# A change to a kernel

A Trainium2 kernel in Tile. Each change is traced through the code before it is run; then its result is given, and at the end why.

## The inputs

From the reference program:

~~~python
kernel_name = 'mk_adj_resnorm_d4_adj_256_d8f031'
~~~

The reference program's inputs, by name, type and shape:

~~~text
x: float32 [32, 512, 256]
adj: float32 [32, 512, 512]
L0_gnn_eps: float32 [1]
L0_gnn_W1: float32 [256, 512]
L0_gnn_b1: float32 [512]
L0_gnn_W2: float32 [512, 256]
L0_gnn_b2: float32 [256]
L1_gnn_W: float32 [256, 256]
L1_gnn_b: float32 [256]
L1_gnn_alpha: float32 []
L2_gnn_W_rel: float32 [256, 256]
L2_gnn_b_rel: float32 [256]
L2_gnn_W_root: float32 [256, 256]
L2_gnn_ln_gamma: float32 [256]
L2_gnn_ln_beta: float32 [256]
L3_gnn_epsilon: float32 []
L3_gnn_W1: float32 [256, 1024]
L3_gnn_b1: float32 [1024]
L3_gnn_rms_weight: float32 [1024]
L3_gnn_W2: float32 [1024, 256]
L3_gnn_b2: float32 [256]
~~~

## The kernel

This version passes the check below.

~~~python
from contextlib import ExitStack
from dataclasses import dataclass, field
import concourse.bass as bass
import concourse.tile as tile
from concourse import mybir
from concourse.masks import make_identity
from concourse._compat import with_exitstack
F32 = mybir.dt.float32
AF = mybir.ActivationFunctionType
ALU = mybir.AluOpType
P = 128
LN_EPS = 1e-5
RMS_EPS = 1e-6
def span(ap):
    n = 1
    for d in ap.shape[1:]:
        n *= d
    return n
def in_psum(x):
    return isinstance(x, Part) and x.room.pool.psum
def matmul_time(n):
    return (0.223 if n <= 128 else 0.003 + n * 0.00167), 0.163
def flip_time(n):
    return 0.001 + n * 0.00085, 0.163
def vector_time(n):
    return 0.06 + n * 0.00106, 0.085
def stats_time(n):
    return 0.095 + n * 0.00092, 0.082
def scalar_time(n):
    return 0.19 + n * 0.00078, 0.1
def gpsimd_time(n):
    return 0.15 + n * 0.0024, 0.05
def power_time(n):
    return 0.37 + n * 0.158, 0.04
def move_time(kbytes):
    return kbytes / 370, 2.8
def spread_time():
    return 0.6, 6.0
HAND = dict(tensor=0.25, vector=0.13, scalar=0.13, gpsimd=0.18, sync=0.2)
RULES = [
    (period, pace, last, near)
    for period, pace in ((30, 1), (60, 1), (76, 1), (76, 2), (84, 2), (90, 3), (1000, 1))
    for last in (20,)
    for near in (0, 1, 2, 4, 8)
]
class Pool:
    def __init__(self, tiles, grain, spare, psum):
        self.tiles, self.grain, self.spare, self.psum = tiles, grain, spare, psum
        self.clear()
    def clear(self):
        self.rooms = [None] * len(self.tiles)
    def free(self):
        return sorted(
            (0.0 if r is None else r.until, i)
            for i, r in enumerate(self.rooms)
            if r is None or not r.left
        )
class Room:
    def __init__(self, pool):
        self.pool = pool
        self.uses = 0
        self.clear()
    def clear(self):
        self.index = None
        self.left = self.uses
        self.until = 0.0
class Part:
    def __init__(self, room, model=None, steps=()):
        self.room, self.steps = room, steps
        self.model = room.pool.tiles[0] if model is None else model
        self.shape = self.model.shape
    def then(self, step):
        return Part(self.room, step(self.model), (*self.steps, step))
    def __getitem__(self, i):
        return self.then(lambda v: v[i])
    def shaped(self, *shape):
        n = 1
        for d in shape:
            n *= d
        names = "abcd"[: len(shape)]
        kw = dict(zip(names, shape))
        return self.then(
            lambda v: v[:, 0:n].rearrange(f"p ({' '.join(names)}) -> p {' '.join(names)}", **kw)
        )
    def strided(self, offset, *dims):
        return self.then(
            lambda v: bass.AP(
                tensor=v.tensor, offset=v.offset + offset, ap=[list(v.ap[0]), *map(list, dims)]
            )
        )
    def spread(self, *shape):
        return self.then(lambda v: v.to_broadcast(list(shape)))
    def place(self):
        v = self.room.pool.tiles[self.room.index]
        for step in self.steps:
            v = step(v)
        return v
@dataclass
class Op:
    graph: int
    rank: tuple
    ways: dict
    port: set
    rooms: list = field(default_factory=list)
    behind: int = 0
    then: list = field(default_factory=list)
    start: float = 0.0
    way: str = ""
class Plan:
    def __init__(self, nc, flight):
        self.nc = nc
        self.flight = flight
        self.ops = []
        self.graph = 0
        self.writer, self.readers = {}, {}
    def grains(self, x):
        part = isinstance(x, Part)
        key, ap = (x.room, x.model) if part else (x.tensor.name, x)
        grain = x.room.pool.grain if part else P
        starts = [ap.offset]
        dims = list(ap.ap)[1:]
        for step, n in dims[:-1]:
            starts = [s + step * i for s in starts for i in range(n)] if step else starts
        step, n = dims[-1]
        return {
            (key, g)
            for s in starts
            for g in range(s // grain, (s + step * (n - 1)) // grain + 1)
        }
    def add(self, ways, out, ins, ordered=None, port=()):
        me = len(self.ops)
        op = Op(self.graph, (self.graph, me), ways, port)
        self.ops.append(op)
        before, results = set(), set()
        writes = self.grains(out) if out is not None else set()
        if ordered is not None:
            writes = writes | {(ordered, "order")}
        reads = set().union(*(self.grains(x) for x in ins)) if ins else set()
        for g in reads:
            if g in self.writer:
                results.add(self.writer[g])
        for g in reads - writes:
            self.readers.setdefault(g, []).append(me)
        for g in writes:
            if g in self.writer:
                before.add(self.writer[g])
            before.update(self.readers.pop(g, ()))
            self.writer[g] = me
        before = (before | results) - {me}
        for i in before:
            self.ops[i].then.append((me, i in results))
        op.behind = len(before)
        for x in (out, *ins):
            if isinstance(x, Part) and x.room not in op.rooms:
                op.rooms.append(x.room)
                x.room.uses += 1
    def do(self, out, *ways, ordered=None):
        ins = []
        port = set()
        for e, method, _, args, kw in ways:
            tiles = [x for x in (*args, *kw.values()) if isinstance(x, (bass.AP, Part))]
            ins += tiles
            if e == "gpsimd" and kw.get("op") != ALU.pow or e == "vector" and not (
                method.startswith("bn_") or any(in_psum(x) for x in tiles)
            ):
                port.add(e)
        def issue(engine, method, args, kw):
            def put(x):
                return x.place() if isinstance(x, Part) else x
            getattr(getattr(self.nc, engine), method)(
                put(out), *(put(x) for x in args), **{k: put(x) for k, x in kw.items()}
            )
        self.add(
            {
                e: (times, lambda e=e, m=method, args=args, kw=kw: issue(e, m, args, kw))
                for e, method, times, args, kw in ways
            },
            out, ins, ordered, port,
        )
    def move(self, engine, out, src, times, inward=True):
        def issue():
            getattr(self.nc, engine).dma_start(
                *(x.place() if isinstance(x, Part) else x for x in (out, src))
            )
        self.add({engine: (times, issue)}, out if inward else None, [] if inward else [src])
    def needs(self, pace, near):
        work, need = {}, []
        dist=[20.0]*len(self.ops)
        for op in self.ops:
            t = op.ways.get("tensor")
            need.append(work.get(op.graph, 0.0) * pace if t else 1e3)
            if t:
                work[op.graph] = work.get(op.graph, 0.0) + t[0][0]
        for i in range(len(self.ops) - 1, -1, -1):
            op = self.ops[i]
            cost = min(sum(w[0]) for w in op.ways.values()) + 0.1
            for n, _ in op.then:
                if self.ops[n].graph == op.graph:
                    need[i] = min(need[i], need[n] - cost)
                    if "tensor" in self.ops[n].ways: dist[i]=0.0
                    else: dist[i]=min(dist[i], dist[n]+cost)
        for i, op in enumerate(self.ops):
            if "tensor" not in op.ways:
                need[i] += near * min(dist[i],20)
        return need
    def best(self):
        rule = min(RULES, key=lambda rule: self.order(*rule)[0])
        return self.order(*rule)[1]
    def order(self, period, pace, last, near):
        final = max(op.graph for op in self.ops) - self.flight + 1
        rank = [
            (min(op.graph, final) * period + max(op.graph - final, 0) * last + need, i)
            for i, (op, need) in enumerate(zip(self.ops, self.needs(pace, near)))
        ]
        behind = [op.behind for op in self.ops]
        ready = [dict.fromkeys(op.ways, 0.0) for op in self.ops]
        left = {}
        for op in self.ops:
            left[op.graph] = left.get(op.graph, 0) + 1
            for r in op.rooms:
                r.clear()
                r.pool.clear()
        free = dict.fromkeys(("tensor", "vector", "scalar", "gpsimd", "sync"), 0.0)
        oldest, port = 0, 0.0
        can_start = {i for i, n in enumerate(behind) if not n}
        done = []
        while can_start:
            while oldest in left and not left[oldest]:
                oldest += 1
            room_at = {}
            def rooms_free(op):
                count = {}
                for r in op.rooms:
                    if r.index is None:
                        count[r.pool] = count.get(r.pool, 0) + 1
                at = 0.0
                for pool, n in count.items():
                    if pool not in room_at:
                        room_at[pool] = pool.free()
                    n += pool.spare[min(op.graph - oldest, len(pool.spare) - 1)]
                    if op.graph - oldest >= self.flight or n > len(room_at[pool]):
                        return None
                    at = max(at, room_at[pool][n - 1][0])
                return at
            best = {}
            for i in can_start:
                op = self.ops[i]
                wait = rooms_free(op)
                if wait is None:
                    continue
                at = {
                    e: max(free[e], wait, ready[i][e], port if e in op.port else 0.0)
                    for e in op.ways
                }
                way = min(at, key=lambda e: at[e] + sum(op.ways[e][0]))
                best.setdefault(way, []).append((at[way], rank[i], i))
            if not best:
                return 1e12, None
            t, engine = min((min(c)[0], e) for e, c in best.items())
            _, _, i = min((r, s, i) for s, r, i in best[engine] if s <= t + 1e-6)
            op = self.ops[i]
            op.start, op.way = t, engine
            busy, tail = op.ways[engine][0]
            free[engine] = t + busy
            if engine in op.port:
                port = t + busy + tail
            for r in op.rooms:
                if r.index is None:
                    r.index = r.pool.free()[0][1]
                    r.pool.rooms[r.index] = r
                r.left -= 1
                r.until = max(r.until, t + busy + tail + 0.1)
            left[op.graph] -= 1
            for n, result in op.then:
                behind[n] -= 1
                for e in ready[n]:
                    if e != engine or e != "tensor" and result:
                        ready[n][e] = max(ready[n][e], t + busy + tail + HAND[e])
                if not behind[n]:
                    can_start.add(n)
            can_start.remove(i)
            done.append(op)
        return max(op.start for op in done), done
@with_exitstack
def tile_gnn_stack(ctx: ExitStack, tc: tile.TileContext, a: dict, out: bass.AP):
    nc = tc.nc
    B, N, D = a["x"].shape
    NC = N // P
    DC = D // P
    HID0 = a["L0_gnn_W1"].shape[1]
    HID3 = a["L3_gnn_W1"].shape[1]
    FC0 = HID0 // P
    FC3 = HID3 // P
    HC = NC // 2
    TH = N // 2
    FH = FC3 // 2
    FLIGHT, ROOMS, SMALL = 3, 34, 12
    const = ctx.enter_context(tc.tile_pool(name="const", bufs=1))
    work = ctx.enter_context(tc.tile_pool(name="work", bufs=1))
    psum = ctx.enter_context(tc.tile_pool(name="psum", bufs=1, space=bass.MemoryType.PSUM))
    plan = Plan(nc, FLIGHT)
    def pool(kind, name, n, size, grain, spare):
        return Pool(
            [kind.tile([P, size], F32, tag=f"{name}{i}", name=f"{name}{i}") for i in range(n)],
            grain, spare, kind is psum,
        )
    banks = pool(psum, "ps", 8, N, N, (0, 2, 2))
    rooms = pool(work, "room", ROOMS, NC * D, P, (0, 6, 10))
    smalls = pool(work, "few", SMALL, 64, 4, (0, 2, 4))
    def vector(method, n, *args, **kw):
        return "vector", method, vector_time(n), args, kw
    def gpsimd(method, n, *args, **kw):
        return "gpsimd", method, gpsimd_time(n), args, kw
    def scalar(func, n, x, **kw):
        return "scalar", "activation", scalar_time(n), (x,), dict(func=func, **kw)
    def mm(o, lhsT, rhs, first, last):
        kw = dict(start=first, stop=last, skip_group_check=True)
        way = "tensor", "matmul", matmul_time(rhs.shape[-1]), (lhsT, rhs), kw
        plan.do(o, way, ordered=o.room)
    def flip(o, x):
        plan.do(o, ("tensor", "transpose", flip_time(P), (x, ident), {}), ordered=o.room)
    def act(o, x, func, **kw):
        plan.do(o, scalar(func, span(o), x, **kw))
    def copy(o, x):
        plan.do(o, scalar(AF.Copy, span(o), x), vector("tensor_copy", span(o), x))
    def both(method, o, x, y, engines):
        plan.do(o, *(e(method, span(o), x, y) for e in engines))
    def add(o, x, y, *engines):
        both("tensor_add", o, x, y, engines or (vector,))
    def sub(o, x, y, *engines):
        both("tensor_sub", o, x, y, engines or (vector,))
    def mul(o, x, y):
        both("tensor_mul", o, x, y, (vector,))
    def ts(o, x, s1, s2, op0, op1=None):
        kw = dict(op0=op0) if op1 is None else dict(op0=op0, op1=op1)
        plan.do(o, vector("tensor_scalar", span(o), x, s1, s2, **kw))
    def stt(o, x, s, y, op0, op1):
        plan.do(o, vector("scalar_tensor_tensor", span(o), x, s, y, op0=op0, op1=op1))
    def inv_sqrt(o, x):
        n = span(o)
        plan.do(
            o, ("gpsimd", "tensor_tensor", power_time(n), (x, mhalf[:, 0:n]), dict(op=ALU.pow))
        )
    def room(*shape):
        return Part(Room(rooms)).shaped(*shape)
    def small(*shape):
        return Part(Room(smalls)).shaped(*shape)
    def bank(*shape):
        return Part(Room(banks)).shaped(*shape)
    def tok():
        return room(NC, D)
    def half(t, h):
        return t[:, h * HC : (h + 1) * HC]
    class Wide:
        def __init__(self, n):
            self.n = n
            self.rooms = [room(2, N) for _ in range(n // 2)]
        def chunk(self, f):
            return self.rooms[f // 2][:, f % 2, :]
        def pair(self, f):
            return self.rooms[f // 2]
    def constant(name, shape):
        return const.tile(shape, F32, tag=name, name=name)
    def row(name):
        v = a[name]
        t = constant(name, [P, v.shape[0]])
        plan.move("scalar", t, v.partition_broadcast(P), spread_time())
        return t
    def col(name):
        v = a[name]
        t = constant(name + "_c", [P, v.shape[0] // P])
        plan.move("scalar", t, v.rearrange("(c p) -> p c", p=P), spread_time())
        return t
    def weight(name):
        w = a[name]
        t = constant(name, [P, w.shape[0] // P, w.shape[1]])
        size = w.shape[0] * w.shape[1] / 256
        plan.move("sync", t, w.rearrange("(c p) f -> p c f", p=P), move_time(size))
        return t
    ctx.enter_context(nc.allow_non_contiguous_dma(reason="small vectors, once"))
    ident = constant("ident", [P, P])
    make_identity(nc, ident)
    ones = constant("ones", [P, 1])
    nc.vector.memset(ones, 1.0)
    mhalf = constant("mhalf", [P, 2 * NC])
    nc.vector.memset(mhalf, -0.5)
    def seven(x, y, z, product, take, put):
        product("m1", x, True)
        t1 = take(x, 0, 0, 0)
        product("m5", z, True)
        t5 = take(z, 1, 1, 1)
        product("m2", y, True)
        put(y, t1, 0, 0)
        product("m6", x, False)
        t6 = take(x, 0, 1, 2)
        product("m3", z, False)
        put(z, t6, 0, 1)
        product("m7", x, False)
        put(x, t5, 1, 1)
        product("m4", x, False)
        put(x, None, 1, 0)
    def left_sums(left, a21, s):
        sub(s[2], left["m1"], a21, vector, gpsimd)
        add(s[0], a21, left["m4"], vector, gpsimd)
        sub(s[1], s[0], left["m1"], vector, gpsimd)
        sub(s[3], left["m2"], s[1], vector, gpsimd)
        left.update(m5=s[0], m6=s[1], m7=s[2], m3=s[3])
    def right_sums(b11, b12, b21, b22, t):
        sub(t[0], b12, b11)
        sub(t[1], b22, t[0])
        sub(t[2], b22, b12, vector, gpsimd)
        sub(t[3], b21, t[1], vector, gpsimd)
        return dict(m1=b11, m2=b21, m3=b22, m4=t[3], m5=t[0], m6=t[1], m7=t[2])
    def weight_sums(name, a11, a12, a21, a22):
        t = constant(name, [P, 3, *a11.shape[1:]])
        left = dict(m1=a11, m2=a12, m4=a22)
        left_sums(left, a21, (a21, *(t[:, i] for i in range(3))))
        return left
    class Adjacency:
        def __init__(self, b):
            self.halves = [room(HC, N) for _ in range(2)]
            for m in range(NC):
                chunk = self.halves[m // HC][:, m % HC, :]
                plan.move("sync", chunk, a["adj"][b][:, m, :], move_time(P * N / 256))
            a11, a12, a21, a22 = (
                self.halves[j][:, :, i * TH : (i + 1) * TH] for i in range(2) for j in range(2)
            )
            self.left = dict(m1=a11, m2=a12, m4=a22)
            self.a21 = a21
        def sums(self):
            with_diagonal, others = room(HC, 2, TH), room(2, HC, TH)
            s1, s3 = (with_diagonal[:, :, i, :] for i in range(2))
            s2, s4 = (others[:, i] for i in range(2))
            left_sums(self.left, self.a21, (s1, s2, s3, s4))
            self.loops = [
                *(self.halves[j].strided(j * TH, (N + P, HC), (1, P)) for j in range(2)),
                with_diagonal.strided(0, (N + P, HC), (TH, 2), (1, P)),
            ]
            kept = room(4 * HC, P)
            self.plain = [
                kept[:, 0:HC], kept[:, HC : 2 * HC],
                kept[:, 2 * HC :].then(lambda v: v.rearrange("p (k s) n -> p k s n", s=2)),
            ]
            for d, o in zip(self.plain, self.loops):
                plan.do(d, gpsimd("tensor_copy", span(o), o), scalar(AF.Copy, span(o), o))
        def restore(self):
            for d, o in zip(self.plain, self.loops):
                plan.do(o, gpsimd("tensor_copy", span(o), d), scalar(AF.Copy, span(o), d))
        def with_loops(self, loop):
            for d, o in zip(self.plain, self.loops):
                wide = loop.unsqueeze(1)
                if len(o.shape) == 4:
                    wide = wide.unsqueeze(1)
                add(o, d, wide.to_broadcast(list(o.shape)), gpsimd, vector)
        def row_sums(self):
            rows = room(N)
            s1, a11, a12 = self.left["m5"], self.left["m1"], self.left["m2"]
            add(rows[:, TH:N], s1[:, 0, :], s1[:, 1, :], gpsimd, vector)
            add(rows[:, 0:TH], a11[:, 0, :], a11[:, 1, :], gpsimd, vector)
            for k in range(HC):
                add(rows[:, 0:TH], rows[:, 0:TH], a12[:, k, :], gpsimd, vector)
            return rows
    def aggregate(x, adjacency):
        aT = room(DC, N)
        blocks = [
            x[:, j * HC : (j + 1) * HC, k * P : (k + 1) * P] for j in range(2) for k in range(2)
        ]
        t = room(4, HC, P)
        right = right_sums(*blocks, [t[:, i] for i in range(4)])
        parts = room(4, TH)
        def product(m, ps, first):
            for k in range(HC):
                mm(ps, right[m][:, k, :], adjacency.left[m][:, k, :], first and k == 0, k == HC - 1)
        def take(ps, i, k, n):
            copy(parts[:, n, :], ps)
            return parts[:, n, :]
        def put(ps, t, i, k):
            o = aT[:, k, i * TH : (i + 1) * TH]
            if t is None:
                copy(o, ps)
            else:
                add(o, ps, t)
        seven(*(bank(TH) for _ in range(3)), product, take, put)
        return aT
    def dense_tok(steps, h):
        ps = bank(HC, D)
        for n, (xT, W) in enumerate(steps):
            for i in range(HC):
                c = h * HC + i
                mm(
                    ps[:, i, :], xT[:, c * P : (c + 1) * P], W,
                    n == 0 and i == 0, n == len(steps) - 1,
                )
        return ps
    def column_sums(t):
        ps = bank(N)
        for c in range(NC):
            mm(ps[:, c : c + 1], t[:, c * P : (c + 1) * P], ones, True, True)
        return ps[:, 0:NC]
    class Norm:
        def __init__(self):
            self.r = tok()
            few = small(64)
            cut = lambda at, n: few[:, at : at + n]
            self.st = [cut(6 * c, 6) for c in range(NC)]
            self.mv = cut(24, 2 * NC).then(lambda v: v.rearrange("p (c i) -> p c i", i=2))
            self.ve, self.rstd, self.shift = (cut(32 + 8 * i, 8) for i in range(3))
        def half(self, h):
            for c in range(h * HC, (h + 1) * HC):
                r = self.r[:, c, :]
                plan.do(self.st[c], ("vector", "bn_stats", stats_time(D), (r,), {}))
                plan.do(self.mv[:, c, :], ("vector", "bn_aggr", stats_time(6), (self.st[c],), {}))
        def scales(self, *affine):
            n = len(affine) * NC
            for i, (m, plus) in enumerate(affine):
                o = self.ve[:, i * NC : (i + 1) * NC]
                ts(o, self.mv[:, :, 1], m, plus, ALU.mult, ALU.add)
            inv_sqrt(self.rstd[:, 0:n], self.ve[:, 0:n])
        def scaled(self, i=0):
            y = tok()
            s, shift = (t[:, i * NC : (i + 1) * NC] for t in (self.rstd, self.shift))
            stt(shift, self.mv[:, :, 0], -1.0, s, ALU.mult, ALU.mult)
            for c in range(NC):
                r, scale = self.r[:, c, :], s[:, c : c + 1]
                plan.do(
                    y[:, c, :],
                    vector(
                        "tensor_scalar", D, r, self.mv[:, c, 0:1], scale,
                        op0=ALU.subtract, op1=ALU.mult,
                    ),
                    scalar(AF.Identity, D, r, scale=scale, bias=shift[:, c : c + 1]),
                )
            return y
    def plus_row(x, r):
        y = tok()
        for c in range(NC):
            add(y[:, c, :], x[:, c, :], r, gpsimd)
        return y
    def fold_norm(W, name):
        ps = bank(N)[:, 0:D]
        for k in range(DC):
            mm(ps, be_2[:, k : k + 1].to_broadcast([P, P]), W[:, k, :], k == 0, k == DC - 1)
        shift = constant(name, [P, D])
        copy(shift, ps)
        for k in range(DC):
            ts(W[:, k, :], W[:, k, :], g_2[:, k : k + 1], None, ALU.mult)
        return shift
    def load_x(b):
        x = tok()
        plan.move("sync", x, a["x"][b].rearrange("(p c) d -> p c d", c=NC), move_time(N * D / 256))
        return x
    def layer0(x, adjacency):
        adjacency.sums()
        adjacency.with_loops(loop0)
        aT = aggregate(x, adjacency)
        adjacency.restore()
        xb = plus_row(x, b2_0)
        h1 = Wide(FC0)
        for f in range(FC0):
            ps = bank(N)
            for k in range(DC):
                mm(ps, W1_0[:, k, f * P : (f + 1) * P], aT[:, k, :], k == 0, k == DC - 1)
            act(h1.chunk(f), ps, AF.Relu, bias=b1_0[:, f : f + 1])
        norm = Norm()
        for h in range(2):
            ps = dense_tok([(h1.chunk(k), W2_0[:, k, :]) for k in range(FC0)], h)
            add(half(norm.r, h), ps, half(xb, h))
            norm.half(h)
        norm.scales((1.0, LN_EPS))
        return norm.scaled()
    def layer1(x, adjacency):
        rows = adjacency.row_sums()
        aT = aggregate(x, adjacency)
        rs = small(NC)
        ts(rs, column_sums(rows), 1.0, None, ALU.mult)
        v, neg, s = tok(), tok(), tok()
        norm = Norm()
        for h in range(2):
            ps = dense_tok([(aT[:, k, :], W_1[:, k, :]) for k in range(DC)], h)
            for i in range(HC):
                c = h * HC + i
                stt(v[:, c, :], b_1, rs[:, c : c + 1], ps[:, i, :], ALU.mult, ALU.add)
            act(half(neg, h), half(v, h), AF.Relu, scale=-1.0)
            stt(half(s, h), half(neg, h), nalpha, half(x, h), ALU.mult, ALU.add)
            stt(half(norm.r, h), half(v, h), 0.0, half(s, h), ALU.max, ALU.add)
            norm.half(h)
        norm.scales((1.0 + LN_EPS, LN_EPS * LN_EPS), (0.25, 0.25 * LN_EPS))
        h = norm.scaled(0)
        xx = norm.scaled(1)
        u = tok()
        for c in range(NC):
            stt(u[:, c, :], shift_rel, rs[:, c : c + 1], shift_2, ALU.mult, ALU.add)
        return h, xx, u
    def layer2(h, xx, u, adjacency):
        aT = aggregate(h, adjacency)
        hT = Wide(DC)
        for j in range(DC):
            ps = bank(N)
            for c in range(NC):
                flip(ps[:, c * P : (c + 1) * P], h[:, c, j * P : (j + 1) * P])
            copy(hT.chunk(j), ps)
        t = tok()
        norm = Norm()
        for h in range(2):
            ps = dense_tok(
                [(hT.chunk(k), Wroot[:, k, :]) for k in range(DC)]
                + [(aT[:, k, :], Wrel[:, k, :]) for k in range(DC)], h,
            )
            add(half(t, h), ps, half(u, h))
            stt(half(norm.r, h), half(t, h), 0.0, half(xx, h), ALU.max, ALU.add)
            norm.half(h)
        adjacency.with_loops(loop3)
        norm.scales((1.0, LN_EPS))
        x = norm.scaled()
        return x, plus_row(x, b2_3)
    def layer3(x, xb, adjacency, b):
        aT = aggregate(x, adjacency)
        hT, acc, t = Wide(FC3), room(N), room(4, TH)
        right = right_sums(
            *(aT[:, k, j * TH : (j + 1) * TH] for k in range(2) for j in range(2)),
            [t[:, i, :] for i in range(4)],
        )
        for f0 in range(0, FH, 2):
            parts = [room(2, 2, TH) for _ in range(2)]
            def product(m, ps, first):
                for i in range(2):
                    w = A1_3[m][:, (f0 + i) * P : (f0 + i + 1) * P]
                    mm(ps[:, i, :], w, right[m], first and i == 0, True)
            def take(ps, i, j, n):
                t = parts[n // 2][:, n % 2]
                shifted(t, ps, i)
                return t
            def shifted(o, ps, i):
                for e in range(2):
                    f = i * FH + f0 + e
                    act(o[:, e, :], ps[:, e, :], AF.Identity, bias=b1_3[:, f : f + 1])
            def put(ps, t, i, j):
                f = i * FH + f0
                o = hT.pair(f)[:, :, j * TH : (j + 1) * TH]
                if t is None:
                    shifted(o, ps, i)
                else:
                    add(o, ps, t)
                if i != j:
                    sq = room(2, N)
                    act(sq, hT.pair(f), AF.Square)
                    if f == 0:
                        add(acc, sq[:, 0, :], sq[:, 1, :], vector, gpsimd)
                    else:
                        add(acc, acc, sq[:, 0, :], vector, gpsimd)
                        add(acc, acc, sq[:, 1, :], vector, gpsimd)
            seven(*(bank(2, TH) for _ in range(3)), product, take, put)
        few = small(2, NC)
        ve, rstd = few[:, 0, :], few[:, 1, :]
        ts(ve, column_sums(acc), 1.0 / HID3, RMS_EPS, ALU.mult, ALU.add)
        inv_sqrt(rstd, ve)
        pr = bank(N)
        for c in range(NC):
            flip(pr[:, c * P : (c + 1) * P], rstd[:, c : c + 1].spread(P, P))
        t1, t2, t4 = (room(FH, TH) for _ in range(3))
        for q in range(0, FH, 2):
            for f in (q, q + 1, FH + q, FH + q + 1):
                mul(hT.chunk(f), hT.chunk(f), pr)
                act(hT.chunk(f), hT.chunk(f), AF.Silu, scale=w_3[:, f : f + 1])
            b11, b12 = (hT.pair(q)[:, :, j * TH : (j + 1) * TH] for j in range(2))
            b22 = hT.pair(FH + q)[:, :, TH:N]
            t1q, t2q = t1[:, q : q + 2], t2[:, q : q + 2]
            sub(t1q, b12, b11)
            sub(t2q, b22, t1q)
            sub(b12, b22, b12, vector, gpsimd)
            sub(t4[:, q : q + 2], hT.pair(FH + q)[:, :, 0:TH], t2q, vector, gpsimd)
        norm = Norm()
        parts = room(4, HC, P)
        def block(t, i, j):
            return t[:, j * HC : (j + 1) * HC, i * P : (i + 1) * P]
        def factor(m, k):
            if m in ("m4", "m5", "m6"):
                return dict(m4=t4, m5=t1, m6=t2)[m][:, k, :]
            f = k if m in ("m1", "m7") else FH + k
            j = 0 if m in ("m1", "m2") else 1
            return hT.chunk(f)[:, j * TH : (j + 1) * TH]
        def product(m, ps, first):
            for k in range(FH):
                for i in range(HC):
                    mm(
                        ps[:, i, :], factor(m, k)[:, i * P : (i + 1) * P], A2_3[m][:, k, :],
                        first and i == 0 and k == 0, k == FH - 1,
                    )
        def take(ps, i, j, n):
            add(parts[:, n], ps, block(xb, i, j))
            return parts[:, n]
        def put(ps, t, i, j):
            add(block(norm.r, i, j), ps, block(xb, i, j) if t is None else t)
            if i == 1:
                norm.half(j)
        seven(*(bank(HC, P) for _ in range(3)), product, take, put)
        norm.scales((1.0, LN_EPS))
        y = norm.scaled()
        place = out[b].rearrange("(p c) d -> p c d", c=NC)
        plan.move("sync", place, y, move_time(N * D / 256), inward=False)
    eps0 = row("L0_gnn_eps")
    x = load_x(0)
    adjacency = Adjacency(0)
    one_eps0 = constant("one_eps0", [P, 1])
    ts(one_eps0, eps0, 1.0, None, ALU.add)
    loop0 = constant("loop0", [P, P])
    ts(loop0, ident, one_eps0, None, ALU.mult)
    W1_0 = weight("L0_gnn_W1")
    b1_0 = col("L0_gnn_b1")
    b2_0 = row("L0_gnn_b2")
    W2_0 = weight("L0_gnn_W2")
    alpha = row("L1_gnn_alpha")
    nalpha = constant("nalpha", [P, 1])
    ts(nalpha, alpha, -1.0, None, ALU.mult)
    W_1 = weight("L1_gnn_W")
    b_1 = row("L1_gnn_b")
    x = layer0(x, adjacency)
    Wrel = weight("L2_gnn_W_rel")
    Wroot = weight("L2_gnn_W_root")
    b_2 = row("L2_gnn_b_rel")
    g_2 = col("L2_gnn_ln_gamma")
    be_2 = col("L2_gnn_ln_beta")
    shift_rel = fold_norm(Wrel, "shift_rel")
    shift_2 = fold_norm(Wroot, "shift_2")
    add(shift_2, shift_2, b_2)
    h = layer1(x, adjacency)
    W1_3 = weight("L3_gnn_W1")
    W2_3 = weight("L3_gnn_W2")
    b1_3 = col("L3_gnn_b1")
    w_3 = col("L3_gnn_rms_weight")
    b2_3 = row("L3_gnn_b2")
    eps3 = row("L3_gnn_epsilon")
    loop3 = constant("loop3", [P, P])
    ts(loop3, ident, eps3, None, ALU.mult)
    H = HID3 // 2
    A1_3 = weight_sums(
        "A1_3", *(W1_3[:, k, i * H : (i + 1) * H] for i in range(2) for k in range(2))
    )
    A2_3 = weight_sums(
        "A2_3",
        *(W2_3[:, k * FH : (k + 1) * FH, i * P : (i + 1) * P] for i in range(2) for k in range(2)),
    )
    layer3(*layer2(*h, adjacency), adjacency, 0)
    for b in range(1, B):
        plan.graph = b
        x, adjacency = load_x(b), Adjacency(b)
        h = layer1(layer0(x, adjacency), adjacency)
        layer3(*layer2(*h, adjacency), adjacency, b)
    with tc.manual_schedule():
        for op in plan.best():
            op.ways[op.way][1]()
_OUT = ((32, 512, 256), "float32")
def kernel(**inputs):
    import numpy as _np
    import concourse.bacc as _bacc
    import concourse.tile as _tile
    from concourse import mybir as _mybir
    from concourse.bass_utils import run_bass_kernel_spmd as _run
    nc = _bacc.Bacc("TRN2", target_bir_lowering=False, num_devices=1)
    arrays, args = {}, {}
    for name, v in inputs.items():
        v = _np.asarray(v)
        if name == "adj":
            b, n, m = v.shape
            v = v.reshape(b, 128, n // 128, 128, m // 128).transpose(0, 3, 4, 2, 1)
            v = v.reshape(b, 128, m // 128, n)
        elif name == "L1_gnn_W":
            v = v.T
        v = _np.ascontiguousarray(v)
        if v.ndim == 0:
            v = v.reshape(1)
        arrays[f"in_{name}_dram"] = v
        args[name] = nc.dram_tensor(
            f"in_{name}_dram", v.shape, _mybir.dt.from_np(v.dtype), kind="ExternalInput"
        ).ap()
    out = nc.dram_tensor(
        "out_0_dram", _OUT[0], _mybir.dt.from_np(_np.dtype(_OUT[1])), kind="ExternalOutput"
    ).ap()
    with _tile.TileContext(nc) as tc:
        tile_gnn_stack(tc, args, out)
    r = _run(nc, [arrays], core_ids=[0])
    return r.results[0]["out_0_dram"]
~~~

## The check

Each version is built for the chip and then run in the instruction-level simulator with its race detector on. The run must end, and the outputs must be finite and agree with the reference within bounds. A version can fail by a data race, a semaphore race, a deadlock, NaN or inf, wrong values, a read of memory that it has not written, or a refusal by the build. The simulator fills memory that was never written with NaN and refuses most reads of bytes that still belong to an earlier tile. Tile gives a tile its slot at its first write; tiles of one tag take their slots in the order in which the code first writes them, while other ready work may be reordered; a deadlock over slots is found when the kernel is built.

## Change 1, to the kernel above

~~~diff
--- before.py
+++ after.py
@@ -9,6 +9,7 @@
 AF = mybir.ActivationFunctionType
 ALU = mybir.AluOpType
 P = 128
+Q = 32
 LN_EPS = 1e-5
 RMS_EPS = 1e-6
 def span(ap):
@@ -117,7 +118,7 @@
         part = isinstance(x, Part)
         key, ap = (x.room, x.model) if part else (x.tensor.name, x)
         grain = x.room.pool.grain if part else P
-        starts = [ap.offset]
+        starts = [ap.offset % ap.ap[0][0]]
         dims = list(ap.ap)[1:]
         for step, n in dims[:-1]:
             starts = [s + step * i for s in starts for i in range(n)] if step else starts
@@ -380,8 +381,6 @@
     ctx.enter_context(nc.allow_non_contiguous_dma(reason="small vectors, once"))
     ident = constant("ident", [P, P])
     make_identity(nc, ident)
-    ones = constant("ones", [P, 1])
-    nc.vector.memset(ones, 1.0)
     mhalf = constant("mhalf", [P, 2 * NC])
     nc.vector.memset(mhalf, -0.5)
     def seven(x, y, z, product, take, put):
@@ -492,11 +491,19 @@
                     n == 0 and i == 0, n == len(steps) - 1,
                 )
         return ps
-    def column_sums(t):
-        ps = bank(N)
-        for c in range(NC):
-            mm(ps[:, c : c + 1], t[:, c * P : (c + 1) * P], ones, True, True)
-        return ps[:, 0:NC]
+    def column_sums(t, put):
+        few = small(16)
+        plan.do(
+            few,
+            (
+                "vector", "tensor_reduce", vector_time(N), (t.shaped(N // Q, Q),),
+                dict(axis=mybir.AxisListType.X, op=ALU.add, apply_transpose=True),
+            ),
+        )
+        for q in range(1, P // Q):
+            add(few[0:Q], few[0:Q], few[q * Q : (q + 1) * Q])
+        for q in range(P // Q):
+            put(slice(q * Q, (q + 1) * Q), few[0:Q, q :: P // Q])
     class Norm:
         def __init__(self):
             self.r = tok()
@@ -572,7 +579,7 @@
         rows = adjacency.row_sums()
         aT = aggregate(x, adjacency)
         rs = small(NC)
-        ts(rs, column_sums(rows), 1.0, None, ALU.mult)
+        column_sums(rows, lambda p, sums: ts(rs[p], sums, 1.0, None, ALU.mult))
         v, neg, s = tok(), tok(), tok()
         norm = Norm()
         for h in range(2):
@@ -652,7 +659,7 @@
             seven(*(bank(2, TH) for _ in range(3)), product, take, put)
         few = small(2, NC)
         ve, rstd = few[:, 0, :], few[:, 1, :]
-        ts(ve, column_sums(acc), 1.0 / HID3, RMS_EPS, ALU.mult, ALU.add)
+        column_sums(acc, lambda p, sums: ts(ve[p], sums, 1.0 / HID3, RMS_EPS, ALU.mult, ALU.add))
         inv_sqrt(rstd, ve)
         pr = bank(N)
         for c in range(NC):
~~~

### Trace

1. The hunks, in the diff's order.
 - `Q = 32` is a new constant.
 - `grains` now starts from `ap.offset % ap.ap[0][0]`. It feeds only the planner's dependency sets.
 - The constant `ones` and its memset go.
 - `column_sums` loses a PSUM bank and four matmuls. It gains a `small(16)`, one transposing `tensor_reduce`, three `add`s over partition slices and four calls of `put`.
 - `layer1` writes `rs` through `put`, one 32-partition slice at a time.
 - `layer3` writes `ve` the same way.

2. `grains`. A full-partition view of a small has row pitch 64 and an offset below 64, so the modulo changes nothing there. For `few[q * Q : (q + 1) * Q]` at q=1 the offset is 32*64 = 2048, and 2048 % 64 = 0. With grain 4 and 16 columns it gives grains 0 to 3, the same as `few[0:Q]`. At q=3 the offset is 6144, and the remainder is again 0. Without the modulo the slices would have received grain numbers of their own and the planner would have missed the edge from the reduce. Broadcast views such as `be_2[:, k : k + 1].to_broadcast([P, P])` put a zero step in a later dim, and dim 0 keeps the row pitch, so the divisor is not zero. `strided` copies `v.ap[0]`. The `move` calls give `grains` only the SBUF side, so no DRAM pattern arrives there.

3. Removed `ones`. Its only reader was the matmul in the old `column_sums`, which goes in the same diff. `ident`, `mhalf` and the other constants stay. The removed matmuls took their ordering from the bank room, and no other operation used that bank.

4. The reduce: which sums land where? `rows` and `acc` are `room(N)`, so `t.shaped(N // Q, Q)` views 512 columns as [128, 16, 32]. The Vector engine's transpose works on 32x32 blocks, as the Trainium skill states on its VectorE page. After it, partition 32g+r of block j holds column 32j+r from the 32 partitions of quadrant g. Reducing the innermost axis gives `few[32g+r, j]` = the sum over quadrant g of t[., 32j+r]. The output is [128, 16], all of `few`, so every partition is written before the adds. Input and output are fp32 in SBUF. The Trainium skill does not say that this instruction takes a transpose flag. The printed lines neither define nor contradict the keyword, so that remains unseen.

5. The adds. For q=1, 2, 3: `add(few[0:Q], few[0:Q], few[q * Q : (q + 1) * Q])`. The first folds partitions 32 to 63 onto 0 to 31, the second 64 to 95, the third 96 to 127. After it, `few[r, j]` is the full sum of column 32j+r. Output and first input coincide element by element, and `tensor_tensor` has no 2-port mode, so no half runs ahead over the other.

6. Can these adds hang? Each has two SBUF inputs that start in different quadrants, which is the `is_A` shape of the VectorE page. The second add reads its second input from quadrant 2, while the first read quadrant 1. Each also depends on the previous add's result in `few[0:Q]`, so a wait on it is needed anyway. Later Vector work that can hang with such an add is what Tile makes wait; this holds outside `tile_critical`, and the code uses `manual_schedule`, not a critical section. No hang follows from the printed lines.

7. Can the build refuse them? The same page says that the compiler back end compares start partitions of SBUF inputs of `tensor_tensor` and refuses differing ones with NCC_IBIR297. `few[0:Q]` and `few[32:64]` differ. Against that, Tile carries a specific ordering for exactly this instruction, which presupposes that such an instruction gets through its own build. Whether the build in this check runs that back-end verifier is not shown. This remains the sharpest open question.

8. The index map of `put`. For q=0 it writes partitions 0 to 31 from `few[0:Q, 0::4]`, blocks 0, 4, 8, 12. For q=3 it writes partitions 96 to 127 from blocks 3, 7, 11, 15. Partition 32q+r, column c receives column 32(q+4c)+r = 128c+32q+r of t. The old matmul put column 128c+p at partition p, and p = 32q+r, so the values agree. The strided view has shape [32, 4], matching `rs[p]`. The start partitions are 0, 32, 64 and 96, and each instruction has one tensor input, so no pair of inputs differs.

9. Ordering into the consumers. `rs[p]` has grain 0 for every q after the modulo. The four writes therefore form a chain of writers, and the later `stt` with `rs[:, c : c + 1]` depends on the last one. In `layer3`, `ve` is columns 0 to 3, grain 0, and `rstd` columns 4 to 7, grain 1. `inv_sqrt(rstd, ve)` reads 128 partitions, all written by the four slices. Tile generates the semaphores from the actual accesses.

10. Slots. Each graph now uses one extra small in `layer1` and one in `layer3`, from 12. Each `few` retires after four `put`s, and `room` stays live through the reduce only. PSUM demand falls by one bank at those points. `best` tries 35 rules and needs one that finishes; `rooms_free` refuses younger graphs through `spare` so the oldest can proceed. The pools' tiles are unchanged in number and size.

11. Numeric check. The sums are fp32, only reassociated: 32 within a quadrant, then four quadrants. `1.0 / HID3` and `RMS_EPS` are applied unchanged. No NaN source appears, since all of `few` is written first.

12. Weighing. Indices, dependencies, slots and initialisation all close. What remains is a refusal of the unequal start partitions or of the transpose flag, neither of which is certain from the printed lines. The riskiest new access is `few[q * Q : (q + 1) * Q]` as second input; it closes through the modulo in `grains` for order and through Tile's ordering of such instructions for the hang. The forecast is a pass, with refusal by the build as the main alternative.

Verdict before the run: it passes the check (chance of passing: 64 in 100).

### Result

The version passed the check.

## Why change 1 passed

A near version read memory that it had not written, or went out of bounds:

~~~text
RuntimeError: Attempt to read data for sbuf tensor few1_107 (id: 41) accessed memory that's partially uninitialized
~~~

From that version to this one:

~~~diff
--- before.py
+++ after.py
@@ -119,5 +119,5 @@
         key, ap = (x.room, x.model) if part else (x.tensor.name, x)
         grain = x.room.pool.grain if part else P
-        starts = [ap.offset]
+        starts = [ap.offset % ap.ap[0][0]]
         dims = list(ap.ap)[1:]
         for step, n in dims[:-1]:
~~~

The weakest place is the planner's dependency keys. The new calls write `rs[p]` and `ve[p]` in four partition slices, while the readers take all 128 partitions: `stt` through `rs[:, c : c + 1]`, and `inv_sqrt(rstd, ve)`. `grains` must give slice and reader the same key. The line `starts = [ap.offset % ap.ap[0][0]]` does so: with row pitch 64 and grain 4, slices 0 to 3 of `rs` all fall in grain 0, so each write follows the previous one and each reader follows the last.

The near version differs in that line alone. There, slices 1, 2 and 3 start at offsets 2048, 4096 and 6144, which are grains 512, 1024 and 1536. A reader of grain 0 finds only the slice-0 writer, so `best` may issue it before the other three. The message, "few1_107 ... partially uninitialized", fits a small tile with only some partitions written. The likely reader is the `stt` on `rs` or `inv_sqrt` on `ve`; the message does not name it. The reduce's own `few` is written whole, and every add also reads `few[0:Q]`, which keeps its edge.

The deciding rule is in the code: `order` issues by the edges `grains` yields. The simulator's refusal of the uninitialized read exposed it.

On a chip. No chip run of this version is shown, and a pass in the simulator leaves that open.

The trace in hindsight. Step 9 decided it: "The four writes therefore form a chain of writers". Steps 2 and 12 misplace what the modulo protects. Step 2 says the planner "would have missed the edge from the reduce"; every add also reads `few[0:Q]`, whose grains 0 to 3 keep that edge or the chain. Step 12 says `few[q * Q : (q + 1) * Q]` "closes through the modulo"; the slices that need it are `rs[p]` and `ve[p]`. Step 3 says "no other operation used that bank"; the old `ts(rs, column_sums(rows), ...)` read it. Steps 4 and 7 left the flag and NCC_IBIR297 open. The check's build accepted both; the VectorE page says the compiler back end refuses differing start partitions, so whether that back end would take these adds stays unsettled.

To carry over. When a change first writes a tile by partition slices under a hand-made dependency tracker, check that the tracker's key is the same for a slice and for a later full-partition read.
